# A change to a kernel

A Trainium2 kernel in raw Bass. Each change is traced through the code before it is run; then its result is given, and at the end why.

## The inputs

From the reference program:

~~~python
kernel_name = 'mk_seq_preln_d1_jaxref_r8_572a75'
~~~

The reference program's inputs, by name, type and shape:

~~~text
L0_attn_x: float32 [8, 1024, 128]
L0_attn_Wq: float32 [1024, 128]
L0_attn_Wk: float32 [1024, 128]
L0_attn_Wv: float32 [1024, 128]
L0_attn_Wg: float32 [8, 128]
L0_attn_bg: float32 [8]
L0_attn_Wdl: float32 [96, 128]
L0_attn_Lparam: float32 [8, 12]
L0_attn_Wo: float32 [128, 1024]
L0_attn_ln_g: float32 [128]
L0_attn_ln_b: float32 [128]
L0_ffn_Wg: float32 [128, 8]
L0_ffn_bg: float32 [8]
L0_ffn_We: float32 [8, 128, 128]
L0_ffn_be: float32 [8, 128]
~~~

## The kernel

This version passes the check below. Parts that the changes do not touch are left out, as marked.

~~~python
from contextlib import ExitStack
import numpy as np
import concourse.bass as bass
from concourse import mybir
P = 128
B, T, D = 8, 1024, 128
H = 8
LV = 12
E = 8
NC = T // P
NH = B * H
NLV = 11
# ... lines 13 to 20 left out
NLOG = LV * H + H
# ... lines 22 to 33 left out
NT = sum(NC - j for j in range(NC))
BIAS_AT = [sum(NC - k for k in range(d)) for d in range(NC)]
GROUPS = []
for _lo in (0, T // 2):
    for _j in range(NC):
        _a = max(_j * P, _lo)
        if _a < _lo + T // 2:
            GROUPS.append((_j, _a, _lo + T // 2))
NG = len(GROUPS)
FIRST_OF = [[_a // (T // 2) for _j, _a, _b in GROUPS].index(f) for f in range(2)]
UNITS = [[(0, 0, 8)], [(1, 1, 7)], [(2, 2, 6)], [(4, 4, 4), (5, 5, 3)], [(3, 3, 5)]]
NU = len(UNITS)
CONST = {}
_at = 0
for _name, _n in (("ma0", NTA * P), ("ma1", NTA * P), ("mb1", NTB * P), ("mb2", NTB * P), ("mb4", NTB * P),
                  ("m9", P), ("m10", P), ("ident", P), ("tri", P), ("suf", P), ("first", E), ("off", TA)):
# ... lines 50 to 54 left out
def constants():
# ... lines 56 to 60 left out
    def put(name, a):
        lo, hi = CONST[name]
        a = a.reshape(a.shape[0], -1)
        out[:a.shape[0], lo:hi] = a
# ... lines 65 to 85 left out
    out[:, CONST["first"][0]:CONST["first"][1]] = E - np.arange(E)
    return out
def program(nc, x, Wq, Wk, Wv, Wg, bg, Wdl, Lparam, Wo, ln_g, ln_b, fWg, fbg, fWe, fbe, masks, table, out):
    m_dram = nc.dram_tensor("m_scratch", [H, P, 2, P], F32, kind="Internal").ap()
    n_dram = nc.dram_tensor("n_scratch", [H // 2, P, 2, 2, P], F32, kind="Internal").ap()
    ea_dram = nc.dram_tensor("ea_scratch", [B, H * LOW, 2, T], F16, kind="Internal").ap()
    eb_dram = nc.dram_tensor("eb_scratch", [B, H * HIGH, 2, T], F16, kind="Internal").ap()
    with ExitStack() as outer:
        def sb(name, shape, dt=F32):
            return outer.enter_context(nc.sbuf_tensor(name, shape, dt))
        cst = sb("cst", [P, NCST - NMASK])
        mask = sb("mask", [P, NMASK], F16)
        rows = sb("rows", [P, NLOG + 2 * P + E])
# ... lines 99 to 113 stand in the diff
Q_U, NV = 2, 4
FULL = [g for g, (_j, _a, _b) in enumerate(GROUPS) if _b - _a == P]
SPLIT = [g for g in range(NG) if g not in FULL]
FULL_KEYS = [GROUPS[g][0] for g in FULL]
SLOTS = H * NG
HALF = T // 2
HC = NC // 2
NA_ROWS = LOW * H
NE_ROWS = NLV * H
HALF_B = TB // 2
LAST_XB = (5, 13)
NGATE = 18
CHAIN_TILE = 6
# ... lines 127 to 132 left out
PE_MORE = {9: [('Y', 0)], 24: [('Y', 1)], 66: [('T', 0)], 80: [('Z', 0), ('T', 1)], 124: [('X', 0)], 128: [('Z', 1)],
# ... lines 134 to 137 left out
DVE_MORE = {16: [('t_stat', 2), ('t_stat', 1), ('t_stat', 0)], 20: [('t_stat', 3)], 21: [('o', 1)],
# ... lines 139 to 142 left out
            192: [('softplus', 1), ('guard', 0)], 200: [('sums', 0)], 204: [('log', 0)], 208: [('up', 1)],
# ... lines 144 to 147 left out
ACT_MORE = {2: [('y', 0)], 33: [('y', 1)], 41: [('t_apply', 0)], 44: [('t_apply', 1), ('t_apply', 3)],
            54: [('t_apply', 2)], 66: [('t_high', 0)], 88: [('t_high', 1)], 116: [('apply2', 0)],
            124: [('x_high', 0), ('apply2', 3)], 134: [('x_high', 1)], 144: [('abs', 0)], 145: [('num', 0)],
            149: [('exp', 0)], 158: [('ln', 0)], 190: [('lnl', 0)], 214: [('l_high', 0)], 240: [('l_high', 1)]}
# ... lines 152 to 155 left out
TOKEN_PIECES = ("T", "Z", "G", "EL")
AUX_KINDS = ("q", "v", "Y", "T", "Z", "X", "L", "G", "EL", "H")
LAST_TAKER = {"Y": (ACT_MORE, "y"), "T": (DVE_MORE, "t_low"), "Z": (DVE_MORE, "z"), "G": (DVE_MORE, "sums"),
# ... lines 159 to 175 left out
FIRST_PIECES = [("C", 0, 0), ("R", 0, 0), ("T", 0, 0), ("T", 0, 1), ("Z", 0, 0), ("Z", 0, 1), ("G", 0, 0),
                ("EL", 0, 0), ("EL", 0, 1), ("q", 0, 0), ("q", 0, 1), ("v", 0, 0), ("v", 0, 1), ("v", 0, 2), ("v", 0, 3),
                ("q", 1, 0), ("q", 1, 1)]
LAST_PIECES = [("Y", B - 1, 0), ("Y", B - 1, 1), ("X", B - 1, 0), ("X", B - 1, 1), ("L", B - 1, 0)]
LAST_SIDE = ((3,), (2, 3))
LAST_CHAIN = 5
AUX_AT = {}
_count, _until = [0, 0], [-1000, -999]
_order = [(p, -99 + _i) for _i, p in enumerate(FIRST_PIECES)]
_order += [p for _n in range(NH) for _g in range(4 * NG) for p in slot_pieces(_n, _g)]
_order += [(p, 4 * NH * NG + _i) for _i, p in enumerate(LAST_PIECES)]
for _p, _at in _order:
    _k = 0 if _until[0] < _until[1] else 1
    AUX_AT[_p] = (len(AUX_AT), _k, _count[_k])
    _count[_k] += 1
# ... lines 191 to 197 stand in the diff
        def pb(name, shape):
            return ctx.enter_context(nc.psum_tensor(name, shape, F32))
        def sem(name):
            return ctx.enter_context(nc.semaphore(name))
        xt_hi = [sb(f"xt_hi{k}", [P, T], F32R) for k in range(2)]
        xt_lo = [sb(f"xt_lo{k}", [P, T], F32R) for k in range(2)]
        mt = [sb(f"mt{k}", [P, 2, P], F32R) for k in range(2)]
        nt = sb("nt", [P, 2, 2, P], F32R)
        ra = [sb(f"ra{k}", [P, NTA, TA, NC], F16) for k in range(2)]
        rb = [sb(f"rb{k}", [KB, NTB, TB, NC], F16) for k in range(2)]
        q_hi = [sb(f"q_hi{k}", [P, T], F32R) for k in range(2)]
        q_lo = [sb(f"q_lo{k}", [P, T], F32R) for k in range(2)]
        q_full = [sb(f"q_full{k}", [P, 2 * P]) for k in range(2)]
        x_full = [sb(f"x_full{k}", [P, 2 * P]) for k in range(2)]
        v_all = sb("v_all", [P, 2, 3, NC, P], F32R)
        v_hi, v_lo = v_all[:, 0], v_all[:, 1]
        v_full = sb("v_full", [P, 3, len(FULL), P])
        w_all = sb("w_all", [P, 2 * NT * P])
        w = [w_all[:, k * NT * P:(k + 1) * NT * P].rearrange("p (i n) -> p i n", n=P) for k in range(2)]
        a_all = sb("a_all", [P, NA * 512])
        a = [a_all[:, k * 512:(k + 1) * 512] for k in range(NA)]
        a_hi = [sb(f"a_hi{k}", [P, 512], F32R) for k in range(NA)]
        a_lo = [sb(f"a_lo{k}", [P, 512], F32R) for k in range(NA)]
        bias = [sb(f"bias{k}", [P, H, NT]) for k in range(2)]
        onesq = sb("onesq", [P, P])
        mhalf, mhalf_exp = sb("mhalf", [P, NC]), sb("mhalf_exp", [P, NC])
# ... lines 224 to 229 stand in the diff
        t_rs, e_rs1, e_rs2 = (sb(f"{k}_rs", [P, NC]) for k in ("t", "e1", "e2"))
        t_sh, e_sh1, e_sh2 = (sb(f"{k}_sh", [P, NC]) for k in ("t", "e1", "e2"))
        z = sb("z", [P, NC, NLOG])
        lz = sb("lz", [P, NC, NLOG])
        gd = sb("gd", [P, NC, H])
        sums = sb("sums", [P, 3, NC, H])
        run = sb("run", [P, NC, H])
        late = sb("late", [P, 2, T])
        x2t = sb("x2t", [P, 2, T], F32R)
        yx, yn = (late[:, k, :].rearrange("p (i c) -> p i c", c=P) for k in range(2))
        x2t_hi, x2t_lo = x2t[:, 0, :], x2t[:, 1, :]
        gl = [sb(f"gl{k}", [P, NC, E]) for k in range(8)]
        gm = [sb(f"gm{k}", [P, NC]) for k in range(6)]
        yt = late[:, 0, :]
        def first_use(at, n, rows_=P):
            return w_all[0:rows_, at:at + n]
        WD = H * P
# ... lines 247 to 253 stand in the diff
        be8 = first_use(W1 + 2 * WD + 4 * E, P, E)
        we_v = we.rearrange("p (e c) -> p e c", e=E)
        wcr = first_use(W1 + 4 * WD, P, NLOG)
        row1 = first_use(W1 + 4 * WD + P, NLOG + 2 * P + E, 1)
        m_two, n_two = (two[:, :, :].rearrange("p a n -> p (a n)").rearrange("p (h k n) -> p h k n", h=H, k=2)
                        for two in (late, x2t))
        o_ps = pb("o_ps", [P, T])
        s_ps = pb("s_ps", [P, 2, 512])
        l_ps = pb("l_ps", [P, 2, 512])
        aux = pb("aux", [P, 2, 512])
        pm = pn = o_ps
        l2_ps = o_ps[:, :].rearrange("p (f c) -> p f c", f=2)
        last_banks = [s_ps[:, 0, :], s_ps[:, 1, :], l_ps[:, 0, :], l_ps[:, 1, :], o_ps[:, 0:512], o_ps[:, 512:], aux[:, 0, :],
                      aux[:, 1, :]]
        NB = len(last_banks)
        side = [w_all[:, k * T:(k + 1) * T].rearrange("p (i c) -> p i c", c=P) for k in range(3)]
        pt = s_ps[:, :, :].rearrange("p a n -> p (a n)")
        mask_in, n_in = sem("mask_in"), sem("n_in")
        s_qk, s_vo, s_we, s_cst, s_ones = (sem(n) for n in ("s_qk", "s_vo", "s_we", "s_cst", "s_ones"))
        s_lw, s_row, s_exp = sem("s_lw"), sem("s_row"), sem("s_exp")
        s_m, s_wot, s_wotc, s_n, s_wet = (sem(n) for n in ("s_m", "s_wot", "s_wotc", "s_n", "s_wet"))
        s_hi, s_lo, s_mst, s_nst = (sem(n) for n in ("s_hi", "s_lo", "s_mst", "s_nst"))
        s_cat, s_rows, s_fwg, s_wes, s_wetc = (sem(n) for n in ("s_cat", "s_rows", "s_fwg", "s_wes", "s_wetc"))
        ra_in, rb_in, m_in = ([sem(f"{n}{k}") for k in range(2)] for n in ("ra_in", "rb_in", "m_in"))
        l_mm, w_done, zeroed = sem("l_mm"), sem("w_done"), sem("zeroed")
        s_mm, a_done, a_hi_done, a_lo_done = sem("s_mm"), sem("a_done"), sem("a_hi_done"), sem("a_lo_done")
        q_full_done, x_full_done = sem("q_full_done"), sem("x_full_done")
# ... lines 281 to 287 stand in the diff
        out_done = [sem(f"out_done{f}") for f in range(2)]
        RA_IN, RB_IN, EL = TA * 16, TB * 16, 4 * 16
        lng = rows[:, NLOG:NLOG + P]
        lnb = rows[:, NLOG + P:NLOG + 2 * P]
        fb = rows[:, NLOG + 2 * P:NLOG + 2 * P + E]
        halves = [slice(f * HC, (f + 1) * HC) for f in range(2)]
        def bank(piece):
            return aux[:, AUX_AT[piece][1], :]
        def freed(piece):
            return aux_free[AUX_AT[piece][1]]
        def wait_full(eng, piece):
            eng.wait_ge(aux_full, AUX_AT[piece][0] + 1)
        def wait_taken(eng, piece):
            eng.wait_ge(freed(piece), AUX_AT[piece][2] + 1)
# ... lines 302 to 314 left out
        def over_experts(col):
            return col[:, :, None].broadcast_to([P, NC, E])
        def permuted(src, r0, r1, q, f):
            return src[r0:r1, :].rearrange("r (q t i) -> r q t i", q=q, i=NC)[:, :, :, f * HC:(f + 1) * HC]
        def per_head(t_):
            return t_.rearrange("p (h c) -> p h c", h=H)
# ... lines 321 to 324 left out
        def load_ra(eng, n, qs):
            b, h = divmod(n, H)
            for q in qs:
                eng.dma_start(ra[n % 2][q * 2 * LOW:(q + 1) * 2 * LOW, :, q, :],
                              ea_dram[b, h * LOW:(h + 1) * LOW, :, q * T // TA:(q + 1) * T // TA]
                              .rearrange("l r (t i) -> (l r) t i", i=NC)).then_inc(ra_in[n % 2], 16)
        def load_rb(eng, n, qs):
            b, h = divmod(n, H)
            for q in qs:
                eng.dma_start(rb[n % 2][q * 2 * HIGH:(q + 1) * 2 * HIGH, :, q, :],
                              eb_dram[b, h * HIGH:(h + 1) * HIGH, :, q * T // TB:(q + 1) * T // TB]
# ... lines 336 to 339 left out
        def mean_var(dve, b, part, stats, mv, ve, s_st, s_mv, s_ve):
# ... lines 341 to 344 left out
            dve.tensor_tensor(mv[:, 1, tiles], even, odd, ALU.add).then_inc(s_mv, 1)
            dve.tensor_tensor(mv[:, 2, tiles], even, odd, ALU.subtract).then_inc(s_mv, 1)
            dve.tensor_tensor(mv[:, 3, tiles], stats[:, tiles, 2], stats[:, tiles, 5], ALU.add).then_inc(s_mv, 1)
            dve.wait_ge(s_mv, base + 3)
            dve.tensor_scalar(mv[:, 0, tiles], mv[:, 1, tiles], -0.5, None, ALU.mult).then_inc(s_mv, 1)
            dve.scalar_tensor_tensor(mv[:, 4, tiles], mv[:, 2, tiles], 0.25, mv[:, 2, tiles], ALU.mult,
                                     ALU.mult).then_inc(s_mv, 1)
            dve.tensor_scalar(mv[:, 5, tiles], mv[:, 3, tiles], 1.0 / D, EPS, ALU.mult, ALU.add).then_inc(s_mv, 1)
            dve.wait_ge(s_mv, base + MEAN_VAR)
            dve.tensor_tensor(ve[:, tiles], mv[:, 4, tiles], mv[:, 5, tiles], ALU.add).then_inc(s_ve, parts(part))
        def pool_mean_var(pool, b, stats, mv, ve, s_st, s_mv, s_ve):
            base = b * MEAN_VAR
            pool.wait_ge(s_st, NC * (b + 1))
            pool.tensor_tensor(mv[:, 1, :], stats[:, :, 1], stats[:, :, 4], ALU.add).then_inc(s_mv, 1)
            pool.tensor_tensor(mv[:, 3, :], stats[:, :, 2], stats[:, :, 5], ALU.add).then_inc(s_mv, 1)
            pool.wait_ge(s_mv, base + 2)
            pool.tensor_scalar(mv[:, 0, :], mv[:, 1, :], -0.5, None, ALU.mult).then_inc(s_mv, 1)
            pool.tensor_scalar(mv[:, 5, :], mv[:, 3, :], 1.0 / D, EPS, ALU.mult, ALU.add).then_inc(s_mv, 1)
            pool.wait_ge(s_mv, base + 4)
            pool.tensor_tensor(mv[:, 2, :], stats[:, :, 1], mv[:, 0, :], ALU.add).then_inc(s_mv, 1)
            pool.wait_ge(s_mv, base + 5)
            pool.tensor_tensor(mv[:, 4, :], mv[:, 2, :], mv[:, 2, :], ALU.mult).then_inc(s_mv, 1)
            pool.wait_ge(s_mv, base + MEAN_VAR)
            pool.tensor_tensor(ve[:, :], mv[:, 4, :], mv[:, 5, :], ALU.add).then_inc(s_ve, 2)
        def apply(eng, b, i0, dst, src, rs, sh, s_sh, s_dst):
            eng.wait_ge(s_sh, 2 * b + i0 // HC + 1)
            for i in range(i0, i0 + 2):
                eng.tensor_scalar(dst[:, i, :], src[:, i, :], rs[:, i:i + 1], sh[:, i:i + 1],
                                  ALU.mult, ALU.add).then_inc(s_dst, 1)
        def token_apply(eng, b, i0):
            apply(eng, b, i0, tx, tx, t_rs, t_sh, t["sh"], t[f"xn{i0 // HC}"])
        def second_apply(eng, b, i0):
            apply(eng, b, i0, yx, yn, e_rs2, e_sh2, e["sh2"], e[f"x2{i0 // HC}"])
        with nc.Block() as block:
            @block.sync
            def _(sp):
                def load_x(b):
                    if b:
                        sp.wait_ge(t["stored"], EL * b)
                    sp.dma_start(tx[:, :, :], x[b].rearrange("(i t) c -> t i c", i=NC)).then_inc(t["x_in"], 16)
# ... lines 385 to 396 left out
                def load_last_x():
                    sp.wait_ge(t["stored"], EL * B)
                    sp.wait_ge(e["xb"], 2 * (B - 1))
                    sp.dma_start(tx[:, :, :], x[B - 1].rearrange("(i t) c -> t i c", i=NC)).then_inc(e["x_in"], 16)
# ... lines 401 to 415 left out
                def load_residual(b):
                    wait_full(sp, ("Y", b, 1))
                    sp.dma_start(yx[:, :, :], x[b].rearrange("(i t) c -> t i c", i=NC)).then_inc(e["x_in"], 16)
# ... lines 419 to 493 left out
            def _(pool):
                def low_a(n, g):
# ... lines 496 to 498 left out
                    pool.tensor_tensor(a_lo[r][:, 0:t1 - t0], a[r][:, 0:t1 - t0], a_hi[r][:, 0:t1 - t0].bitcast(F32),
                                       ALU.subtract).then_inc(a_lo_done, 1)
                def deviation(b, part, ve, rs, s_ve, s_rs):
                    tiles = tiles_of(part)
                    pool.wait_ge(s_ve, upto(b, part))
                    pool.tensor_tensor(rs[:, tiles], ve[:, tiles], mhalf[:, tiles], ALU.pow).then_inc(s_rs, parts(part))
                    pool.wait_ge(s_rs, upto(b, part))
                def token_deviation(b):
                    deviation(b, None, t_ve, t_rs, t["ve"], t["rs"])
                    pool.tensor_tensor(t_sh[:, :], t_mv[:, 0, :], t_rs[:, :], ALU.mult).then_inc(t["sh"], 2)
# ... lines 509 to 528 left out
                def shifted_x(b, f):
                    src = tx if b == B - 1 else yx
                    pool.wait_ge(e["x_in"], 16 * (b + 1))
# ... lines 532 to 538 left out
                def base(b, f):
# ... lines 540 to 546 left out
                    wait_taken(pool, ("T", b, f))
                    cols = slice(f * HALF, (f + 1) * HALF)
                    pool.tensor_tensor(yt[:, cols], xt_hi[b % 2][:, cols].bitcast(F32), xt_lo[b % 2][:, cols].bitcast(F32),
# ... lines 550 to 564 left out
                def more(b, place):
                    for kind, i in POOL_MORE.get(place, ()):
                        if kind == "t_dev" and b + 1 < B:
                            pool_mean_var(pool, b + 1, t_st, t_mv, t_ve, t["st"], t["mv"], t["ve"])
# ... lines 569 to 618 left out
            def _(act):
                def exps(n, u):
# ... lines 621 to 623 left out
                    if h == 0 and u == 0:
                        act.wait_ge(t["bias"], NC * (b + 1))
                    slot = 0
                    for d, i0, cnt in UNITS[u]:
                        l_tiles = l_region(n, u)[:, :, slot * HF:(slot + cnt) * HF].rearrange("p f (c i) -> p f c i", i=cnt)
                        slot += cnt
                        for i in range(i0, i0 + cnt):
                            for dd in (range(d, i + 1) if d == 5 else (d,)):
                                j = i - dd
                                last = act.activation(
                                    w[k][:, W_AT[j] + dd, :].rearrange("p (f c) -> p f c", f=2),
                                    l_tiles[:, :, :, i - i0], ACT.Exp,
                                    bias=bias[b % 2][:, h, BIAS_AT[dd] + j:BIAS_AT[dd] + j + 1])
                    last.then_inc(w_done, 1)
                def high_v(p, u):
                    piece = ("v", p, u)
                    r = v_ring(p)[0]
                    wait_full(act, piece)
                    if 2 * u + 1 in FULL_KEYS:
                        act.activation(v_full[:, r, FULL_KEYS.index(2 * u + 1), :],
                                       bank(piece)[:, 2 * P:4 * P].rearrange("p (e n) -> p e n", e=2),
                                       ACT.Copy).then_inc(v_full_done, 1)
                    act.activation(v_hi[:, r, 2 * u:2 * u + 2, :].rearrange("p e j n -> p j e n"),
                                   bank(piece).rearrange("p (j e n) -> p j e n", j=2, e=2),
                                   ACT.Copy).then_inc(v_hi_done, 1)
                def high_a(n, g):
                    j, t0, t1 = GROUPS[g]
                    r = (n * NG + g) % NA
                    act.wait_ge(a_done, n * NG + g + 1)
# ... lines 653 to 658 stand in the diff
                                   ACT.Copy).then_inc(x_full_done, 1)
                    act.activation(xt_hi[b % 2][:, f * HALF:(f + 1) * HALF], bank(("T", b, f)), ACT.Copy).then_inc(t["hi"], 1)
                def token_abs(b):
                    for f in range(2):
                        wait_taken(act, ("Z", b, f))
                    act.activation(lz[:, :, :], z[:, :, :], ACT.Abs).then_inc(t["abs"], 1)
                def token_exp(b):
                    act.wait_ge(t["abs"], b + 1)
                    act.activation(lz[:, :, :], lz[:, :, :], ACT.Exp, scale=-1.0).then_inc(t["exp"], 1)
                def token_ln(b):
                    act.wait_ge(t["exp"], b + 1)
                    act.activation(lz[:, :, :], lz[:, :, :], ACT.Ln, bias=1.0).then_inc(t["ln"], 1)
                def level_ln(b):
                    act.wait_ge(t["lamc"], b + 1)
                    act.activation(lz[:, :, 0:NE_ROWS], z[:, :, 0:NE_ROWS], ACT.Ln).then_inc(t["lnl"], 1)
                def level_high(b, f):
                    piece = ("EL", b, f)
                    wait_full(act, piece)
                    for r0, r1, q in EL_ROWS:
                        act.activation(permuted(elt_hi, r0, r1, q, f),
                                       bank(piece)[r0:r1, :].rearrange("r (i t q) -> r q t i", q=q, i=HC),
                                       ACT.Copy).then_inc(t["el_hi"], 1)
                def take_y(b, f):
# ... lines 682 to 684 left out
                    act.activation(yn[:, halves[f], :].rearrange("p i c -> p (i c)"), bank(("Y", b, f)),
                                   ACT.Copy).then_inc(freed(("Y", b, f)), 1)
                def token_shift(b, i0):
                    act.wait_ge(t["sh"], 2 * b + i0 // HC + 1)
                    for i in range(i0, i0 + 2):
                        act.activation(tx[:, i, :], tx[:, i, :], ACT.Identity, bias=t_sh[:, i:i + 1],
                                       scale=t_rs[:, i:i + 1]).then_inc(t[f"xn{i0 // HC}"], 1)
                def second_shift(b, i0):
                    act.wait_ge(e["sh2"], 2 * b + i0 // HC + 1)
                    for i in range(i0, i0 + 2):
                        act.activation(yx[:, i, :], yn[:, i, :], ACT.Identity, bias=e_sh2[:, i:i + 1],
                                       scale=e_rs2[:, i:i + 1]).then_inc(e[f"x2{i0 // HC}"], 1)
                def high_x2(b, f):
                    wait_full(act, ("X", b, f))
                    act.activation(x2t_hi[:, f * HALF:(f + 1) * HALF], bank(("X", b, f)), ACT.Copy).then_inc(e["hi"], 1)
# ... lines 700 to 709 left out
                def more(b, place):
                    for kind, i in ACT_MORE.get(place, ()):
                        if kind == "t_high" and b + 1 < B:
                            token_high(b + 1, i)
                        if kind == "abs" and b + 1 < B:
                            token_abs(b + 1)
                        if kind == "exp" and b + 1 < B:
                            token_exp(b + 1)
                        if kind == "ln" and b + 1 < B:
                            token_ln(b + 1)
                        if kind == "lnl" and b + 1 < B:
# ... lines 721 to 733 left out
                act.dma_start(wcr[0:LV * H, :], Wdl).then_inc(s_lw, 16)
                act.dma_start(wcr[LV * H:NLOG, :], Wg).then_inc(s_lw, 16)
                act.dma_start(be8, fbe).then_inc(s_lw, 16)
                for at, n, src in ((0, LV * H, Lparam.rearrange("(a h) l -> a (h l)", a=1)),
                                   (LV * H, H, bg.rearrange("(a h) -> a h", a=1)),
                                   (NLOG, P, ln_g.rearrange("(a h) -> a h", a=1)),
                                   (NLOG + P, P, ln_b.rearrange("(a h) -> a h", a=1)),
                                   (NLOG + 2 * P, E, fbg.rearrange("(a h) -> a h", a=1))):
                    act.dma_start(row1[0:1, at:at + n], src).then_inc(s_row, 16)
                act.dma_start(fwg, fWg).then_inc(s_row, 16)
# ... lines 744 to 746 left out
                token_exp(0)
                token_ln(0)
                act.wait_ge(s_wot, 1)
                act.activation(wot, pt, ACT.Copy).then_inc(s_wotc, 1)
                level_ln(0)
                for f in range(2):
                    level_high(0, f)
                act.wait_ge(t["el_hi"], 4)
                store_el_part(act, 0, 0)
                act.wait_ge(s_n, 1)
                act.activation(n_two[:, :, 0, :], per_head(pn[:, :]), ACT.Copy).then_inc(s_hi, 1)
                act.activation(mhalf_exp[:, :], mhalf[:, :], ACT.Exp).then_inc(s_exp, 1)
                act.wait_ge(t["stored"], EL)
                act.wait_ge(zeroed, 4)
                load_ra(act, 0, range(TA // 2, TA))
                load_rb(act, 0, range(HALF_B))
                act.wait_ge(s_cat, 4)
                act.wait_ge(s_fwg, 2)
                for u in range(NU):
                    exps(0, u)
                act.wait_ge(s_rows, 1)
                act.wait_ge(s_wetc, 2)
                for n in range(NH):
                    b, h = divmod(n, H)
                    for place in range(4 * NG):
                        g = place // 4
                        if place % 4 == 1 and g in SPLIT:
                            high_a(n, g)
                        if place % 4 == 2 and g in U_AT and n + 1 < NH:
                            exps(n + 1, U_AT[g])
                        if n % 2 and place in V_HIGH and n + 1 < NH:
                            high_v((n + 1) // 2, V_HIGH[place])
                        more(b, 4 * NG * h + place)
# ... lines 780 to 793 left out
            def _(dve):
                def take_q(n, u):
                    piece = ("q", n, u)
                    cols = slice(u * HALF, (u + 1) * HALF)
                    wait_full(dve, piece)
                    dve.tensor_copy(q_hi[n % 2][:, cols], bank(piece)).then_inc(q_hi_done, 1)
                    dve.wait_ge(q_hi_done, Q_U * n + u + 1)
                    dve.tensor_copy(q_full[n % 2][:, u * P:(u + 1) * P], bank(piece)[:, HALF - P:]).then_inc(q_full_done, 1)
                    dve.wait_ge(q_full_done, Q_U * n + u + 1)
                    dve.tensor_tensor(q_lo[n % 2][:, cols], bank(piece), q_hi[n % 2][:, cols].bitcast(F32),
                                      ALU.subtract).then_inc(freed(piece), 1)
                def low_v(p, u):
# ... lines 806 to 809 left out
                    dve.tensor_tensor(v_lo[:, r, 2 * u:2 * u + 2, :].rearrange("p e j n -> p j e n"),
                                      bank(piece).rearrange("p (j e n) -> p j e n", j=2, e=2),
                                      v_hi[:, r, 2 * u:2 * u + 2, :].bitcast(F32).rearrange("p e j n -> p j e n"),
                                      ALU.subtract).then_inc(freed(piece), 1)
                def first_v(u):
# ... lines 815 to 817 left out
                    if 2 * u + 1 in FULL_KEYS:
                        dve.tensor_copy(v_full[:, r, FULL_KEYS.index(2 * u + 1), :],
                                        bank(piece)[:, 2 * P:4 * P].rearrange("p (e n) -> p e n", e=2)).then_inc(v_full_done, 1)
                    dve.tensor_copy(v_hi[:, r, 2 * u:2 * u + 2, :].rearrange("p e j n -> p j e n"),
                                    bank(piece).rearrange("p (j e n) -> p j e n", j=2, e=2)).then_inc(v_hi_done, 1)
# ... lines 823 to 834 left out
                def take_o(b, f):
                    dve.wait_ge(o_done, 2 * b + f + 1)
                    dve.wait_ge(y_base, 2 * b + f + 1)
                    cols = slice(f * HALF, (f + 1) * HALF)
                    dve.tensor_tensor(yt[:, cols], o_ps[:, cols], yt[:, cols], ALU.add).then_inc(y_done, 1)
                def statistics(src, stats, i0, s_st):
                    for i in range(i0, i0 + 2):
                        dve.bn_stats(stats[:, i, :], src[:, i, :]).then_inc(s_st, 1)
                def token_statistics(b, i0):
                    dve.wait_ge(t["x_in"], 16 * (b + 1))
                    statistics(tx, t_st, i0, t["st"])
                def token_mean(b):
                    mean_var(dve, b, None, t_st, t_mv, t_ve, t["st"], t["mv"], t["ve"])
# ... lines 848 to 853 stand in the diff
                                      ALU.subtract).then_inc(freed(piece), 1)
                def add_biases(b, f):
                    piece = ("Z", b, f)
                    wait_full(dve, piece)
                    dve.tensor_tensor(z[:, halves[f], :], bank(piece)[:, 0:HC * NLOG].rearrange("p (i n) -> p i n", i=HC),
                                      over(rows[:, 0:NLOG], NLOG, HC), ALU.add).then_inc(freed(piece), 1)
                def softplus(b, f):
                    dve.wait_ge(t["ln"], b + 1)
                    dve.scalar_tensor_tensor(z[:, halves[f], :], z[:, halves[f], :], 0.0, lz[:, halves[f], :], ALU.max,
                                             ALU.add).then_inc(t["lam"], 1)
                def guard(b):
                    dve.wait_ge(t["lam"], 2 * (b + 1))
                    dve.tensor_scalar(gd[:, :, :], z[:, :, LV * H:NLOG], -1.0, None, ALU.mult).then_inc(t["g"], 1)
                    dve.tensor_scalar(z[:, :, 0:NE_ROWS], z[:, :, 0:NE_ROWS], 1e-19, None, ALU.max).then_inc(t["lamc"], 1)
                by_head = sums[:, :, :, :].rearrange("p k i h -> p k h i")
                def take_sums(b):
# ... lines 870 to 872 left out
                    dve.tensor_copy(sums[:, :, :, :].rearrange("p k i h -> p (k i h)"),
                                    bank(piece)[:, 0:3 * NC * H]).then_inc(freed(piece), 1)
                    wait_taken(dve, piece)
                    dve.tensor_scalar(bias[k][:, :, 0:NC], by_head[:, 0], -1.0, -FLOOR, ALU.mult, ALU.min).then_inc(t["bias"], 1)
                    dve.tensor_scalar(run[:, :, :], sums[:, 0], FLOOR, None, ALU.max).then_inc(t["run"], 1)
                    dve.tensor_copy(bias[k][:, :, BIAS_AT[1]:BIAS_AT[1] + NC - 1],
                                    by_head[:, 1, :, 0:NC - 1]).then_inc(t["bias"], 1)
                def decays(b):
                    k = b % 2
                    for d in range(2, NC):
                        n = NC - d
                        dve.wait_ge(t["bias"], b * NC + d)
                        dve.tensor_tensor(bias[k][:, :, BIAS_AT[d]:BIAS_AT[d] + n],
                                          bias[k][:, :, BIAS_AT[d - 1]:BIAS_AT[d - 1] + n],
                                          by_head[:, 2, :, d - 1:NC - 1], ALU.add).then_inc(t["bias"], 1)
                def level_logs(b, f):
                    i0 = f * HC
                    dve.wait_ge(t["lnl"], b + 1)
                    dve.wait_ge(t["run"], b + 1)
                    for l0, l1, at in ((0, LOW, 0), (LOW, NLV, NA_ROWS)):
                        n_l = l1 - l0
                        dve.tensor_tensor(z[:, i0:i0 + HC, at:at + n_l * H].rearrange("p i (h l) -> p i l h", h=H),
                                          lz[:, i0:i0 + HC, l0 * H:l1 * H].rearrange("p i (l h) -> p i l h", h=H),
                                          run[:, i0:i0 + HC, None, :].broadcast_to([P, HC, n_l, H]),
                                          ALU.add).then_inc(t["ell"], 1)
                def low_logs(b, f):
                    piece = ("EL", b, f)
                    for part, (r0, r1, q) in enumerate(EL_ROWS):
                        dve.wait_ge(t["el_hi"], b * 4 + f * 2 + part + 1)
                        dve.tensor_tensor(permuted(elt_lo, r0, r1, q, f),
                                          bank(piece)[r0:r1, :].rearrange("r (i t q) -> r q t i", q=q, i=HC),
                                          permuted(elt_hi, r0, r1, q, f),
                                          ALU.subtract).then_inc(freed(piece) if part else t["el_lo"], 1)
# ... lines 906 to 914 left out
                def last_sums(f):
# ... lines 916 to 918 left out
                    for i in range(f * HC, (f + 1) * HC):
                        dve.wait_ge(e["r0"], NC * b + i + 1)
                        last = dve.scalar_tensor_tensor(yn[:, i, :], yn[:, i, :], e_rs1[:, i:i + 1], tx[:, i, :], ALU.mult,
# ... lines 922 to 952 left out
                def low_x2(b, f):
                    piece = ("X", b, f)
                    cols = slice(f * HALF, (f + 1) * HALF)
                    dve.wait_ge(e["hi"], 2 * b + f + 1)
                    dve.tensor_tensor(x2t_lo[:, cols], bank(piece), x2t_hi[:, cols].bitcast(F32),
                                      ALU.subtract).then_inc(freed(piece), 1)
                def gates(b, step):
# ... lines 960 to 965 left out
                    place = over(c("first"), E, NC)
# ... lines 967 to 972 left out
                    if step == 0:
                        piece = ("L", b, 0)
                        wait_full(dve, piece)
                        two = bank(piece)[:, 0:2 * NC * E].rearrange("p (i k e) -> p i k e", i=NC, k=2)
                        link(dve.tensor_tensor(gl[3][:, :, :], two[:, :, 0, :], over(fb, E, NC), ALU.add))
                        dve.tensor_tensor(gl[0][:, :, :], two[:, :, 1, :], gl[3][:, :, :], ALU.add).then_inc(freed(piece), 1)
                        wait_taken(dve, piece)
                        link(dve.tensor_reduce(gm[0][:, :], gl[0][:, :, :], AX, ALU.max))
                        link(dve.tensor_tensor(gl[1][:, :, :], gl[0][:, :, :], over_experts(gm[0]), ALU.subtract))
# ... lines 982 to 994 left out
                def add_up(b, hh):
# ... lines 996 to 1002 left out
                    for acc, k, need in turns:
# ... lines 1004 to 1007 left out
                        if (f, k) == (0, 3):
                            ins = dve.tensor_scalar(acc[:, i, :], bank(piece)[:, k * P:(k + 1) * P], gl[0][:, i, ex:ex + 1],
                                                    None, ALU.mult)
                        else:
                            ins = dve.scalar_tensor_tensor(acc[:, i, :], bank(piece)[:, k * P:(k + 1) * P],
                                                           gl[0][:, i, ex:ex + 1], acc[:, i, :], ALU.mult, ALU.add)
                        ins.then_inc(freed(piece) if last else e["chain"], 1)
                def more(b, place):
                    for kind, i in DVE_MORE.get(place, ()):
# ... lines 1017 to 1026 left out
                        if kind == "sums" and b + 1 < B:
# ... lines 1028 to 1037 left out
                            first_statistics(b - 1, 2 * i)
                        if kind == "stat2" and b:
                            second_statistics(b - 1, 2 * i)
                        if kind == "x_low" and b:
                            low_x2(b - 1, i)
                        if kind == "gate" and b:
                            gates(b - 1, i)
                        if kind == "up" and b:
                            add_up(b - 1, i)
                dve.memset(onesq[:, :], 1.0).then_inc(ready, 1)
                dve.wait_ge(s_cst, 16)
                for i0 in range(0, NC, 2):
                    token_statistics(0, i0)
# ... lines 1051 to 1065 stand in the diff
                                pr[:, 0:LV * H].rearrange("p (h l) -> p l h", h=H)).then_inc(s_rows, 1)
                dve.tensor_copy(rows[:, LV * H:], pr[:, LV * H:NLOG + 2 * P + E]).then_inc(freed(("R", 0, 0)), 1)
                for i0 in range(0, HC, 2):
                    token_apply(dve, 0, i0)
                for f in range(2):
                    token_low(0, f)
                dve.wait_ge(s_rows, 1)
                wait_taken(dve, ("R", 0, 0))
                for f in range(2):
                    add_biases(0, f)
                dve.tensor_copy(fwg2[:, 0:E], fwg).then_inc(s_fwg, 1)
                dve.wait_ge(s_fwg, 1)
                dve.tensor_tensor(fwg2[:, E:], fwg, fwg2[:, 0:E].bitcast(F32), ALU.subtract).then_inc(s_fwg, 1)
# ... lines 1079 to 1084 left out
                dve.scalar_tensor_tensor(m_two[:, :, 1, :].bitcast(F32R), per_head(pm[:, :]), float(SCALE), m_two[:, :, 0, :], ALU.mult,
                                         ALU.subtract).then_inc(s_lo, 1)
# ... lines 1087 to 1093 left out
                dve.tensor_tensor(n_two[:, :, 1, :], per_head(pn[:, :]), n_two[:, :, 0, :].bitcast(F32), ALU.subtract).then_inc(s_lo, 1)
# ... lines 1095 to 1101 left out
                dve.scalar_tensor_tensor(we_v, shift_e[:, :, None].broadcast_to([P, E, P]), 1.0 / D, we_v, ALU.mult,
# ... lines 1103 to 1106 left out
                dve.tensor_copy(wet_hi[:, :], pt).then_inc(s_wetc, 1)
                dve.wait_ge(s_wetc, 1)
                dve.tensor_tensor(wet_lo[:, :], pt, wet_hi[:, :].bitcast(F32), ALU.subtract).then_inc(s_wetc, 1)
# ... lines 1110 to 1146 left out
            def _(pe):
                def three(o, a_hi, a_lo, hi, lo):
                    pe.matmul(o, a_hi, hi, start=True, stop=False)
                    pe.matmul(o, a_hi, lo, start=False, stop=False)
                    return pe.matmul(o, a_lo, hi, start=False, stop=True)
# ... lines 1152 to 1190 left out
                def scores(n, g):
# ... lines 1192 to 1205 left out
                    three(s_ps[:, g % 2, 0:t1 - t0], xt_hi[b % 2][:, keys], xt_lo[b % 2][:, keys],
# ... lines 1207 to 1232 left out
                def claim(piece):
                    if AUX_AT[piece][2]:
                        pe.wait_ge(freed(piece), AUX_AT[piece][2])
                    return bank(piece)
                def query(n, u):
                    o = claim(("q", n, u))
                    xk = n // H % 2
                    cols = slice(u * HALF, (u + 1) * HALF)
                    if u == 0:
                        pe.wait_ge(m_in[n % 2], 16 * (n // 2 + 1))
                    if n % H == 0:
                        wait_taken(pe, ("T", n // H, u))
                    three(o, mt[n % 2][:, 0, :], mt[n % 2][:, 1, :], xt_hi[xk][:, cols],
                          xt_lo[xk][:, cols]).then_inc(aux_full, 1)
                def value(p, u):
# ... lines 1248 to 1252 left out
                    for jj in range(2):
                        keys = slice((2 * u + jj) * P, (2 * u + jj + 1) * P)
                        last = three(o[:, jj * 2 * P:(jj + 1) * 2 * P], xt_hi[xk][:, keys], xt_lo[xk][:, keys], n_hi, n_lo)
                    last.then_inc(aux_full, 1)
                def turn_y(b, f):
                    o = claim(("Y", b, f))
                    pe.wait_ge(y_done, 2 * b + f + 1)
                    for i in range(HC):
                        last = pe.transpose(o[:, i * P:(i + 1) * P], yt[:, (f * HC + i) * P:(f * HC + i + 1) * P], c("ident"))
                    last.then_inc(aux_full, 1)
                def turn_x(b, f):
                    o = claim(("T", b, f))
                    pe.wait_ge(t[f"xn{f}"], HC * (b + 1))
                    for i in range(HC):
                        last = pe.transpose(o[:, i * P:(i + 1) * P], tx[:, f * HC + i, :], c("ident"))
# ... lines 1268 to 1278 stand in the diff
                    pe.wait_ge(t["g"], b + 1)
                    gv = gd[:, :, :].rearrange("p i h -> p (i h)")
                    for f, lhs in enumerate((c("tri"), c("suf"), onesq[:, :])):
                        last = pe.matmul(o[:, f * NC * H:(f + 1) * NC * H], lhs, gv, start=True, stop=True)
                    last.then_inc(aux_full, 1)
                def turn_logs(b, f):
                    o = claim(("EL", b, f))
                    pe.wait_ge(t["ell"], 4 * b + 2 * (f + 1))
                    for i in range(HC):
                        last = pe.transpose(o[0:NE_ROWS, i * P:(i + 1) * P], z[:, f * HC + i, 0:NE_ROWS], c("ident"))
                    last.then_inc(aux_full, 1)
                def turn_x2(b, f):
                    o = claim(("X", b, f))
# ... lines 1292 to 1295 left out
                def gate_logits(b):
# ... lines 1297 to 1299 left out
                    for i in range(NC):
                        if i % HC == 0:
                            wait_taken(pe, ("X", b, i // HC))
                        tok = slice(i * P, (i + 1) * P)
                        both = o[:, 2 * i * E:(2 * i + 2) * E]
                        pe.matmul(both, x2t_hi[:, tok], fwg2[:, :], start=True, stop=True, skip_group_check=True)
                        last = pe.matmul(both[:, 0:E], x2t_lo[:, tok], fwg2[:, 0:E], start=False, stop=True,
                                         skip_group_check=True)
                    last.then_inc(aux_full, 1)
                def experts(b, hh):
                    o = claim(("H", b, hh))
                    i, f = divmod(hh, 2)
                    tok = slice(i * P, (i + 1) * P)
                    cols = slice(f * HALF, (f + 1) * HALF)
                    if b == 0 and hh == 0:
                        pe.wait_ge(s_wetc, 2)
                    three(o, x2t_hi[:, tok], x2t_lo[:, tok], wet_hi[:, cols], wet_lo[:, cols]).then_inc(aux_full, 1)
                def last_experts(hh):
# ... lines 1318 to 1326 left out
                    tok = slice(i * P, (i + 1) * P)
                    cols = slice(f * HALF, (f + 1) * HALF)
                    three(last_banks[hh % NB], x2t_hi[:, tok], x2t_lo[:, tok], wet_hi[:, cols],
                          wet_lo[:, cols]).then_inc(e["h_full"], 1)
                def piece(kind, n, i):
# ... lines 1332 to 1337 left out
                    if kind == "T":
# ... lines 1339 to 1351 left out
                def turn_level_weights():
                    o = claim(("C", 0, 0))
                    pe.transpose(o[:, 0:NLOG], wcr, c("ident")[0:NLOG, 0:NLOG])
                    pe.transpose(o[:, NLOG:NLOG + E], be8, c("ident")[0:E, 0:E]).then_inc(aux_full, 1)
                def spread_rows():
                    o = claim(("R", 0, 0))
                    fb_at = NLOG + 2 * P
                    pe.matmul(o[:, 0:fb_at + E], ones[0:1, :], row1, start=True, stop=True, skip_group_check=True)
                    pe.matmul(o[:, fb_at:fb_at + E], minus, fwg, start=False, stop=True,
# ... lines 1361 to 1380 left out
                def turn_expert_weights():
                    pe.wait_ge(s_wes, 3)
                    for k in range(E):
                        cols = slice(k * P, (k + 1) * P)
                        last = pe.transpose(pt[:, cols], we[:, cols], c("ident"))
                    last.then_inc(s_wet, 1)
                def keep_busy(o, count):
                    for _ in range(count):
                        pe.matmul(o, mask[:, 0:P], mask[:, 0:4 * P], start=True, stop=True, skip_group_check=True)
                pe.wait_ge(s_cst, 16)
                pe.wait_ge(s_lw, 48)
                turn_level_weights()
                pe.wait_ge(s_ones, 2)
                pe.wait_ge(s_row, 16 * 6)
# ... lines 1395 to 1401 stand in the diff
                turn_out_weights()
                pe.wait_ge(ready, 2)
                decay_sums(0)
                for f in range(2):
                    turn_logs(0, f)
                value_weights()
                for u in range(Q_U):
                    query(0, u)
                pe.wait_ge(mask_in, 16)
                keep_busy(s_ps[:, 1, :], 7)
                for u in range(2):
                    value(0, u)
                for u in range(NU):
# ... lines 1415 to 1425 left out
                keep_busy(bank(("q", 1, 0)), 10)
# ... lines 1427 to 1450 left out
def kernel(**inputs):
# ... lines 1452 to 1464 left out
    args.append(nc.dram_tensor("out_0", [B, T, D], F32, kind="ExternalOutput").ap())
# ... lines 1466 to 1468 left out
~~~

## The check

Each version is built for the chip and then run in the instruction-level simulator with its race detector on. The run must end, and the outputs must be finite and agree with the reference within bounds. A version can fail by a data race, a semaphore race, a deadlock, NaN or inf, wrong values, a read of memory that it has not written, or a refusal by the build. The simulator fills memory that was never written with NaN and refuses most reads of bytes that still belong to an earlier tile. The race detector takes semaphore waits and drains, with what follows from them, as order. Queue order serves between TensorE's matmuls and transposes, except in the row-tile case below; on another engine it does not order a compute instruction's write after an earlier compute instruction's read, whatever the distance. It also counts as data races, when nothing orders them, two engines on one PSUM bank and 32-partition quadrant, reads included; two matmuls from different row tiles of one tiling mode into one bank and quadrant; and two Pool instructions in which different Q7 cores both read or both write the same 16 partitions, the cores being counted from each operand's start partition. A wait on an engine's compute instruction covers its earlier compute instructions. Most reads of SBUF or PSUM bytes last written under another tensor's name are refused, padding included.

## Change 1, to the kernel above

~~~diff
--- before.py
+++ after.py
@@ -99,15 +99,14 @@
         wet_hi = sb("wet_hi", [P, E * P], F32R)
         wet_lo = sb("wet_lo", [P, E * P], F32R)
         fwg2 = sb("fwg2", [P, 2 * E], F32R)
-        wcat_hi = sb("wcat_hi", [P, NLOG], F32R)
-        wcat_lo = sb("wcat_lo", [P, NLOG], F32R)
+        wcat = sb("wcat", [P, NLOG])
         def c(name, rows_=P):
             return cst[0:rows_, CONST[name][0] - NMASK:CONST[name][1] - NMASK]
         def m(name, rows_=P):
             return mask[0:rows_, CONST[name][0]:CONST[name][1]]
         main_stage(nc, x, Wq, Wk, Wv, Wg, bg, Wdl, Lparam, Wo, ln_g, ln_b, fWg, fbg, fWe, fbe, masks, table, out,
                    m_dram, n_dram, ea_dram, eb_dram, cst, mask, m, c, rows,
-                   wet_hi, wet_lo, fwg2, wcat_hi, wcat_lo)
+                   wet_hi, wet_lo, fwg2, wcat)
 MEAN_VAR = 6
 LAG = 5
 NA = LAG + 1
@@ -191,7 +190,7 @@
     _until[_k] = _at
 def main_stage(nc, x, Wq, Wk, Wv, Wg, bg, Wdl, Lparam, Wo, ln_g, ln_b, fWg, fbg, fWe, fbe, masks, table, out,
                m_dram, n_dram, ea_dram, eb_dram, cst, mask, m, c, rows,
-               wet_hi, wet_lo, fwg2, wcat_hi, wcat_lo):
+               wet_hi, wet_lo, fwg2, wcat):
     with ExitStack() as ctx:
         def sb(name, shape, dt=F32):
             return ctx.enter_context(nc.sbuf_tensor(name, shape, dt))
@@ -224,6 +223,7 @@
         tx = sb("tx", [P, NC, P])
         elt_hi = tx[:, 0:HC, :].bitcast(F16).rearrange("p i c -> p (i c)")[0:NE_ROWS]
         elt_lo = tx[:, HC:NC, :].bitcast(F16).rearrange("p i c -> p (i c)")[0:NE_ROWS]
+        xt_all = tx[:, :, :].rearrange("p i c -> p (i c)")
         t_st, e_st1, e_st2 = (sb(f"{k}_st", [P, NC, 6]) for k in ("t", "e1", "e2"))
         t_mv, e_mv1, e_mv2 = (sb(f"{k}_mv", [P, 6, NC]) for k in ("t", "e1", "e2"))
         t_ve, e_ve1, e_ve2 = (sb(f"{k}_ve", [P, NC]) for k in ("t", "e1", "e2"))
@@ -247,7 +247,7 @@
         wq, wk, wo = (first_use(i * WD, WD) for i in range(3))
         wot = a_all[:, 0:WD]
         ones, minus = (first_use(at, P) for at in (4 * WD, 3 * WD))
-        wcr_t, fwg = first_use(4 * WD + 2 * P, NLOG), first_use(4 * WD + 2 * P + NLOG, E)
+        fwg = first_use(4 * WD + 2 * P, E)
         W1 = NT * P
         wv, we = (first_use(W1 + i * WD, WD) for i in range(2))
         be_t, wsum, shift_e = (first_use(W1 + 2 * WD + i * E, E) for i in range(3))
@@ -281,7 +281,7 @@
         q_hi_done, v_hi_done, v_full_done = sem("q_hi_done"), sem("v_hi_done"), sem("v_full_done")
         o_done, y_done, y_base, ready = sem("o_done"), sem("y_done"), sem("y_base"), sem("ready")
         aux_full, aux_free = sem("aux_full"), [sem(f"aux_free{k}") for k in range(2)]
-        t = {k: sem(f"t_{k}") for k in ("x_in st mv ve rs sh xn0 xn1 hi abs exp ln lam g lamc sums run bias lnl ell el_hi "
+        t = {k: sem(f"t_{k}") for k in ("x_in st mv ve rs sh xn0 xn1 xt hi abs exp ln lam g lamc sums run bias lnl ell el_hi "
                                         "el_lo stored").split()}
         e = {k: sem(f"e_{k}") for k in ("x_in xb st1 mv1 ve1 rs1 r0 r1 x1 st2 mv2 ve2 rs2 ms2 sh2 x20 x21 hi gate gexp gates "
                                         "chain total last h_full h_act h_chain side").split()}
@@ -653,6 +653,7 @@
                     act.activation(a_hi[r][:, 0:t1 - t0], a[r][:, 0:t1 - t0], ACT.Copy).then_inc(a_hi_done, 1)
                 def token_high(b, f):
                     wait_full(act, ("T", b, f))
+                    act.activation(xt_all[:, f * HALF:(f + 1) * HALF], bank(("T", b, f)), ACT.Copy).then_inc(t["xt"], 1)
                     if b >= 2:
                         act.wait_ge(y_done, 2 * (b - 1))
                     act.activation(x_full[b % 2][:, f * P:(f + 1) * P], bank(("T", b, f))[:, HALF - P:],
@@ -848,6 +849,7 @@
                 def token_low(b, f):
                     piece = ("T", b, f)
                     cols = slice(f * HALF, (f + 1) * HALF)
+                    dve.wait_ge(t["xt"], 2 * b + f + 1)
                     dve.wait_ge(t["hi"], 2 * b + f + 1)
                     dve.wait_ge(x_full_done, 2 * b + f + 1)
                     dve.tensor_tensor(xt_lo[b % 2][:, cols], bank(piece), xt_hi[b % 2][:, cols].bitcast(F32),
@@ -1051,15 +1053,10 @@
                 token_mean(0)
                 wait_full(dve, ("C", 0, 0))
                 pc = bank(("C", 0, 0))
-                dve.tensor_copy(wcr_t[:, 0:LV * H].rearrange("p (l h) -> p l h", h=H),
+                dve.tensor_copy(wcat[:, 0:LV * H].rearrange("p (l h) -> p l h", h=H),
                                 pc[:, 0:LV * H].rearrange("p (h l) -> p l h", h=H)).then_inc(s_cat, 1)
                 dve.tensor_copy(be_t, pc[:, NLOG:NLOG + E]).then_inc(s_cat, 1)
-                dve.tensor_copy(wcr_t[:, LV * H:], pc[:, LV * H:NLOG]).then_inc(freed(("C", 0, 0)), 1)
-                wait_taken(dve, ("C", 0, 0))
-                dve.wait_ge(s_cat, 2)
-                dve.tensor_copy(wcat_hi[:, :], wcr_t).then_inc(s_cat, 1)
-                dve.wait_ge(s_cat, 3)
-                dve.tensor_tensor(wcat_lo[:, :], wcr_t, wcat_hi[:, :].bitcast(F32), ALU.subtract).then_inc(s_cat, 1)
+                dve.tensor_copy(wcat[:, LV * H:], pc[:, LV * H:NLOG]).then_inc(freed(("C", 0, 0)), 1)
                 wait_full(dve, ("R", 0, 0))
                 pr = bank(("R", 0, 0))
                 dve.tensor_copy(rows[:, 0:LV * H].rearrange("p (l h) -> p l h", h=H),
@@ -1268,11 +1265,10 @@
                     last.then_inc(aux_full, 1)
                 def token_logits(b, f):
                     o = claim(("Z", b, f))
-                    wait_taken(pe, ("T", b, f))
+                    pe.wait_ge(t["xt"], 2 * b + f + 1)
                     for i in range(HC):
                         tok = slice((f * HC + i) * P, (f * HC + i + 1) * P)
-                        last = three(o[:, i * NLOG:(i + 1) * NLOG], xt_hi[b % 2][:, tok], xt_lo[b % 2][:, tok],
-                                     wcat_hi[:, :], wcat_lo[:, :])
+                        last = pe.matmul(o[:, i * NLOG:(i + 1) * NLOG], xt_all[:, tok], wcat[:, :], start=True, stop=True)
                     last.then_inc(aux_full, 1)
                 def decay_sums(b):
                     o = claim(("G", b, 0))
@@ -1395,7 +1391,8 @@
                 spread_rows()
                 for f in range(2):
                     turn_x(0, f)
-                pe.wait_ge(s_cat, 4)
+                pe.wait_ge(s_cat, 2)
+                wait_taken(pe, ("C", 0, 0))
                 for f in range(2):
                     token_logits(0, f)
                 query_weights()
~~~

### Trace

1. The hunks in order.
 - Allocation: `wcat_hi`, `wcat_lo` (F32R, [128, NLOG]) become one `wcat` (F32, [128, NLOG]).
 - The call of `main_stage` and its signature follow that.
 - `xt_all` is added: a [128, 1024] view of `tx`, the tensor that also carries `elt_hi` and `elt_lo`.
 - `wcr_t` is gone from `w_all`; `fwg` moves to `4 * WD + 2 * P`.
 - A semaphore `t["xt"]` is added.
 - `token_high` gains a ScalarE copy from the T bank to `xt_all`.
 - `token_low` gains a wait on `t["xt"]`.
 - The DVE start-up writes `wcat` directly; the two instructions that made hi and lo, with their `s_cat` increments and three waits, are removed.
 - `token_logits` uses one fp32 matmul per tile and waits on `t["xt"]` in place of the T piece being taken.
 - The PE start-up waits `s_cat` 2 and C taken, where it waited `s_cat` 4.

2. Shapes and legality. NLOG = 12*8 + 8 = 104. `wcat[:, :]` is [128, 104] fp32 as the moving operand, and `xt_all[:, tok]` is [128, 128] fp32 as the stationary one. The output is columns i*104 to (i+1)*104 of one bank; with HC = 4 the last ends at 416, below 512. Both operands are fp32 in SBUF, the form of `decay_sums` with `c("tri")` and `gd`. The start=True of a tile clears bits over the whole bank (the Trainium skill, PSUM page), but each tile has a single matmul and nothing accumulates later, so no partial sum is lost. `fwg` occupies w_all columns 4352 to 4360; W1 = 36*128 = 4608, so it stays short of `wv`. `minus` is 3072 to 3200 and `ones` 4096 to 4224: no overlap. The SBUF need shrinks by one 104-column fp32 tensor. One semaphore is added.

3. Can ACT overwrite `tx` while something still needs it? `turn_x(b,f)` transposes `tx[:, f*HC + i, :]`, the same half, columns f*512 to f*512+512, that ACT then writes. ACT stands behind `wait_full(act, ("T", b, f))`, and that increment comes from the last of the four transposes. The TensorE page of the Trainium skill says matmuls complete in program order, and the check counts a wait as covering the engine's earlier instructions. For f = 0 the half still to be transposed is untouched. The statistics reads of `tx` precede the applies through `t["sh"]`, and PE waits on `t["xn{f}"]`. Closed.

4. Can `elt_hi` or `elt_lo` overwrite `xt_all` before the logits read it? `level_high` writes `elt_hi` (tx columns 0 to 511) after EL is full. EL needs `t["ell"]`, that needs `lnl`, that needs `lamc`, that needs both `softplus` halves, which need `ln`, `exp`, then `token_abs`, which waits for Z of both halves to be taken. So all eight logit matmuls are behind. `low_logs` waits on `t["el_hi"]`, behind the same chain. The next batch's `load_x` waits on `t["stored"]`. Closed.

5. PSUM bank of T. ACT reads it three times in `token_high`; DVE reads it in `token_low` after `t["xt"]` >= 2b+f+1, `t["hi"]` and `x_full_done`, then increments `freed`. For b=0, f=0 the wait is 1, for f=1 it is 2, and for b=7, f=1 it is 16, with two increments per batch on ACT. PE reaches that bank again only through `claim`, which waits for the freed count. The looser wait in `token_logits` thus lets no second engine into the T bank.

6. `xt_lo` was covered by the old wait in `token_logits`. Is it still covered before its readers? `query` has `if n % H == 0: wait_taken(pe, ("T", n // H, u))` for both u. At start-up `value(0, u)` follows both queries on PE. Lines 1248 to 1252 of `value` are left out; later claims of the same bank also wait past T. No fault shows here.

7. Start-up of `wcat`. DVE's copy of columns 0:96 gives `s_cat` 1, the `be_t` copy gives 2, and the copy of columns 96:104 frees C. PE waits `s_cat` >= 2 and C taken: all 104 columns are written before the first logits. `turn_x(0, 0)` already claims behind an earlier piece, so the added wait makes no cycle.

8. Who else counts `s_cat`? Before the change its increments were: `wcr_t` copy 1, `be_t` copy 2, `wcat_hi` 3, `wcat_lo` 4. The removed lines `dve.wait_ge(s_cat, 2)`, `dve.wait_ge(s_cat, 3)` and PE's wait for 4 fit those four exactly. After it, two increments are left among the printed lines. The ACT start-up still reads:
 `load_rb(act, 0, range(HALF_B))`
 `act.wait_ge(s_cat, 4)`
 `act.wait_ge(s_fwg, 2)`
 `for u in range(NU): exps(0, u)`.
 No hunk covers that place; the diff goes from the hunk at 848 back to the one at 653 without touching the ACT preamble near line 764. The purpose of the wait was to keep `exps`, which write `w[0]` = w_all columns 0 to 4607, off `wcr_t`, which lay at 4352 to 4455. The tensor is gone, and the wait stayed.

9. Can anything else raise `s_cat` to 4? The printed increments are only the two copies, once each, outside any loop. Some start-up lines are left out, but the old sequence 2, 3, 4 leaves no place for a further increment before PE's old wait for 4 without making it passable early, and no printed line adds one. So the semaphore stops at 2.

10. Consequence. ACT stands at `s_cat` >= 4 for ever and never issues `exps(0, 0)`. `w_done` stays at 0, `high_a(0, g)` never runs and `a_hi_done` stays at 0; the main loop of ACT, which is the only producer of these, is never entered. PE and Pool then wait on them, and the output for no batch can be finished. Nothing earlier on ACT is blocked: `token_exp(0)`, `level_ln(0)`, `level_high` and the store are in front of the wait, so the run gets to this place and stops.

11. Weighing. The `xt_all` alias, the riskiest new access, closes through `aux_full` and the Z/EL chain. The operands are legal, and no race shows in start-up before the stop. The wait of ACT for a count of 4 on a semaphore that gets only 2 is certain on every schedule. The forecast is a run that hangs in start-up, ACT waiting on `s_cat`.

Verdict before the run: it deadlocks (chance of passing: 3 in 100).

### Result

The version deadlocked.

~~~text
DeadlockException: Deadlock detected!
simulate(): machine quiescent with 36 timeline(s) still parked — deadlock:
  core 0 I-126: parked on SemWait { wait: SyncWait { sync_type: semaphore, id: 130, ant_name: Some("l_mm"), wait_mode: sem_ge_imm, wait_value: Some(5), wait_reg: None }, receive_overhead_ns: 0 }
  core 0 I-13933: parked on SemWait { wait: SyncWait { sync_type: semaphore, id: 131, ant_name: Some("w_done"), wait_mode: sem_ge_imm, wait_value: Some(1), wait_reg: None }, receive_overhead_ns: 29 }
  core 0 I-2083: parked on SemWait { wait: SyncWait { sync_type: semaphore, id: 135, ant_name: Some("a_hi_done"), wait_mode: sem_ge_imm, wait_value: Some(1), wait_reg: None }, receive_overhead_ns: 35 }
[cut]
~~~

## Trying a fix

Steps 8 to 10 found it: `s_cat` gets two increments, and ACT's `act.wait_ge(s_cat, 4)` precedes `exps(0, u)`. The parked waits for `w_done` 1 and `a_hi_done` 1 follow; `l_mm` 5 likely belongs to a later load. The message is cut, so ACT's own wait is not shown.

~~~diff
--- before.py
+++ after.py
@@ -762,5 +762,5 @@
                 load_ra(act, 0, range(TA // 2, TA))
                 load_rb(act, 0, range(HALF_B))
-                act.wait_ge(s_cat, 4)
+                act.wait_ge(s_cat, 2)
                 act.wait_ge(s_fwg, 2)
                 for u in range(NU):
~~~

The two copies raise `s_cat` to 2, so ACT reaches `exps(0, u)`. The area they overwrite no longer holds `wcr_t`; `fwg` at columns 4352 to 4360 stays behind `s_fwg` 2, and `be_t` lies in `w[1]`. No count or space is added. The risk is a fault that the hang hid: an order once given by the wait for T taken, a left-out wait on `s_cat`, or a wrong value from the `tx` alias. The printed waits close the alias, so passing is likely. Chance of passing: 83 in 100.

The patched version passed the check.

The run confirms that the lowered wait ends the hang; the patched version was not run on a chip. It cures the fault and gives up no part of the change. The wait adds no order of its own: DVE raises `s_fwg` to 2 only after both `s_cat` copies, and ACT waits for that next. Naming a later load as the waiter for `l_mm` was a guess at left-out lines.

## Why change 1 failed

The rule comes from the code: the increments that a semaphore gets must add up to at least the count that a wait on it asks for. In the earlier kernel the `wcat_hi` and `wcat_lo` instructions supplied the third and fourth increments of `s_cat`, which met ACT's wait. PE's own wait was lowered with them; ACT's was not.

A chip would hang too (not run); the Trainium skill's page on debugging hangs names unsatisfiable semaphore waits as a cause.

The trace in hindsight. The forecast was right. Steps 8 and 9 decided it, and they hold.

Step 10 has a false clause, "the main loop of ACT, which is the only producer of these": `w_done` is also raised by the start-up `exps(0, u)`. That stands behind the same wait, so the conclusion holds.

Step 5's "only through `claim`" is too wide as well. `keep_busy(bank(("q", 1, 0)), 10)` writes the bank of T (0, 1) with no claim in its line, and `last_banks` holds both aux banks. The first stands behind `query(0, 1)`, which waits for that T piece to be taken; the waits of `last_experts` are left out.

Recounted and correct: 104 columns, end at 416, `fwg` at 4352 to 4360, W1 = 4608, `t["xt"]` up to 16.

Step 9 leaned in part on left-out start-up lines, and the patched version's pass, with only that wait lowered to 2, supports it. Step 6 left `value` partly unseen. The patched version keeps the `xt_all` alias and the loosened wait in `token_logits`, so those doubts are settled for the simulator only. The trace named no second fault, and the run showed none.

To carry over. When a change removes instructions that increment a semaphore, recount its remaining increments and compare them with every wait on it on every engine, including waits that guarded a buffer the change has deleted.
